# A change to a kernel

A Trainium2 kernel in raw Bass. Each change is traced through the code before it is run; then its result is given, and at the end why.

## The inputs

From the reference program:

~~~python
kernel_name = 'mk_hybrid_d1_jaxref_r8_64d692'
~~~

The reference program's inputs, by name, type and shape:

~~~text
L0_attn_a_x: float32 [16, 256, 128]
L0_attn_a_wq: float32 [128, 128]
L0_attn_a_bq: float32 [128]
L0_attn_a_wk: float32 [128, 128]
L0_attn_a_bk: float32 [128]
L0_attn_a_wv: float32 [128, 128]
L0_attn_a_bv: float32 [128]
L0_attn_a_wo: float32 [128, 128]
L0_attn_a_bo: float32 [128]
L0_attn_b_W_qkv: float32 [128, 384]
L0_attn_b_b_qkv: float32 [384]
L0_attn_b_W_proj: float32 [128, 128]
L0_attn_b_b_proj: float32 [128]
L0_ffn_Wr: float32 [128, 8]
L0_ffn_Wg: float32 [8, 128, 512]
L0_ffn_Wu: float32 [8, 128, 512]
L0_ffn_Wd: float32 [8, 512, 128]
~~~

## The kernel

This version passes the check below. Parts that the changes do not touch are left out, as marked.

~~~python
import math
import struct
from contextlib import ExitStack
import concourse.bass as bass
from concourse import mybir
F32 = mybir.dt.float32
BF16 = mybir.dt.bfloat16
I32 = mybir.dt.int32
ALU = mybir.AluOpType
ACT = mybir.ActivationFunctionType
AX_X = mybir.AxisListType.X
P = 128
B, T, D = 16, 256, 128
H, HD = 16, 8
NBLK = B * T // P
TERMS = 6
ROWS = TERMS * HD
E, HID = 8, 512
HB = HID // P
G = 2
HALF = NBLK // 2
SIZE = (16, 16)
BASE = (0, SIZE[0])
QUADS = (SIZE[0] // 4, SIZE[1] // 4)
TILES = 2 * NBLK + E - 1
OWN = 2 * SIZE[0] + E - 1
EARLY = 2 * SIZE[0] - E + 1
PART = SIZE[1] // 2
OWN_A = 2 * (SIZE[0] + PART) + E - 1
CST_DESC, CST_TILE, CST_HEAD, CST_TRIU = 0, E, E + TILES, E + TILES + P
CST_COLS = CST_TRIU + P
FETCH = 3
EPS = 1e-5
NEG = -3.0e38
MINUS_ONES = struct.unpack("<f", bytes([0x80, 0xBF, 0x80, 0xBF]))[0]
DEPTH_SCALE = float(12.0 ** -0.5)
PCH = 23
MASKED = B - 2
POS = [8 * (h // 8) + 4 * (h % 2) + (h % 8) // 2 for h in range(H)]
RING = 3
RSQRT_MAGIC = float(0x5F3759DF)
def blocks(n):
    return NBLK * (n // G) + BASE[n % G]
def quads(n):
    return blocks(n) // 4
def after(eng, sem, value):
    if isinstance(value, int) and value <= 0:
        return
    eng.wait_ge(sem, value)
class Layer:
    pass
def build(nc, A, out):
    with ExitStack() as ctx:
        def sb(name, shape, dt=F32):
            return ctx.enter_context(nc.sbuf_tensor(name, shape, dt))
        def psum(name):
            return ctx.enter_context(nc.psum_tensor(name, [P, 512], F32))
        def sem(name):
            return ctx.enter_context(nc.semaphore(name))
        def dram(name, shape, dt=F32):
            return nc.dram_tensor(name, shape, dt, kind="Internal").ap()
        psS = [psum("psS0"), psum("psS1")]
        psT = [psum("psT0"), psum("psT1")]
        psO = [psum("psO0"), psum("psO1")]
        psM = psum("psM")
        psN = psum("psN")
        psY = [psN, psO[0]]
        x = sb("x", [P, NBLK, D])
        cst = sb("cst", [P, CST_COLS])
        mean_rstd = sb("mean_rstd", [P, NBLK, 2])
        bn6 = sb("bn6", [P, NBLK, 6])
        nwt = sb("nwt", [P, 3, NBLK])
        ident = sb("ident", [P, P])
        identb = sb("identb", [P, P], BF16)
        trib = sb("trib", [P, P], BF16)
        tritb = sb("tritb", [P, P], BF16)
        ones_row = sb("ones_row", [1, T])
        xs = sb("xs", [P, 2, D])
        xT = [sb(f"xT{r}", [P, T]) for r in range(RING)]
        qk = sb("qk", [P, 2, T])
        rest = sb("rest", [P, 2, T])
        part = sb("part", [P, 2, 3, T], BF16)
        qst = [sb(f"qst{r}", [P, 8, T], BF16) for r in range(RING)]
        kst = [sb(f"kst{r}", [P, 8, T], BF16) for r in range(RING)]
        vp = [sb(f"vp{r}", [P, 2, H, 32]) for r in range(RING)]
        mx3 = sb("mx3", [P, 2, 3, 8])
        mxu = sb("mxu", [P, 2, 2, 8])
        mrow = sb("mrow", [8, 2, T], BF16)
        pT = sb("pT", [P, 8, 512])
        oT = sb("oT", [P, 4, T])
        rden = sb("rden", [P, H])
        on = sb("on", [P, D])
        onT = sb("onT", [P, D])
# ... lines 94 to 98 left out
        prow = sb("prow", [1, 8, H])
        half = sb("half", [1, 2, H])
        scb = [sb(f"scb{r}", [P, 2, H]) for r in range(RING)]
        neg_shift = [sb(f"neg_shift{r}", [8, 2]) for r in range(RING)]
# ... lines 103 to 106 left out
        def gathered(g, pair):
            return pT_rows[:, pair, :] if g == 0 else xn[:, pair, :]
        triu = sb("triu", [P, P], BF16)
        onesb = sb("onesb", [P, P], BF16)
# ... lines 111 to 154 left out
        s_lnA = sem("s_lnA")
        s_const = sem("s_const")
        s_const_dve = sem("s_const_dve")
        s_chain = sem("s_chain")
        s_ln = [sem("s_ln0"), sem("s_ln1"), sem("s_ln2"), sem("s_ln3")]
# ... lines 160 to 177 left out
        def link(ins):
            chain[0] += 1
            ins.then_inc(s_chain, 1)
            nc.vector.wait_ge(s_chain, chain[0])
        SEMS = ["w", "w_vo", "wp", "bcol_ps", "bcol", "xs", "xT_ps", "xT", "qk_ps", "qk", "split", "scr_w", "stack",
# ... lines 183 to 187 left out
        def layer(tag, causal):
            L = Layer()
            L.tag, L.causal = tag, causal
            L.s = {n: sem(f"{tag}_{n}") for n in SEMS}
            L.w_in = sb(f"w_in{tag}", [P, 4, D])
            L.w_perm = sb(f"w_perm{tag}", [P, 2, D])
            L.b_in, L.b_perm = b_in, b_perm
            L.b_wide = sb(f"b_wide{tag}", [P, 2, D])
            L.b_col = sb(f"b_col{tag}", [P, 2])
            L.pe_hook = L.act_hook = L.dve_hook = L.pool_hook = L.sp_hook = None
            return L
        LA = layer("A", True)
        LB = layer("B", False)
        LB.s["pT"] = LB.s["exp"]
        def kcols(L):
            return 384 if L.causal else 512
        def pe_setup(pe, L):
            s = L.s
            pe.wait_ge(s["wp"], 4)
            pe.wait_ge(s_const_dve, 2)
            for o in range(2):
                last = nc.tensor.matmul(psM[:, o:o + 1], L.b_perm[0:1, o, :], ones_row[0:1, 0:1],
                                        start=(o == 0), stop=True, skip_group_check=True)
            last.then_inc(s["bcol_ps"], 1)
        def pe_xT(pe, L, j):
            s = L.s
            after(pe, s["xs"], j + 1)
            if not L.causal:
                after(pe, s["bc"], 2 * (j - 1))
                after(pe, s["row"], 4 * j)
            after(pe, s["v"], j - 2)
            after(pe, s["qk"], 2 * j)
            after(pe, s["bcol"], 1)
            after(pe, s["v_ps"], j - 4)
            for k in range(2):
                last = nc.tensor.transpose(psM[:, k * P:(k + 1) * P], xs[:, k, :], ident[:])
            last.then_inc(s["xT_ps"], 1)
        def pe_qk(pe, L, j):
            s = L.s
            after(pe, s["xT"], j + 1)
            for o in range(2):
                last = nc.tensor.matmul(psM[:, o * T:(o + 1) * T], L.w_perm[:, o, :], xT[j % 3][:],
                                        start=(o == 0), stop=True, skip_group_check=True)
            last.then_inc(s["qk_ps"], 1)
        def pe_qsum(pe, L, j):
            s = L.s
            after(pe, s["col"], 4 * j + 2)
            after(pe, s["v"], j - 1)
            after(pe, s["bc"], 2 * (j - 1))
            nc.tensor.matmul(psM[:, 0:T], head_ones, absq[:],
                             start=True, stop=True, skip_group_check=True).then_inc(s["qsum_ps"], 1)
        def pe_rows(pe, L, j):
            s = L.s
            after(pe, s["col"], 4 * j + 4)
            after(pe, s["qsum"], j + 1)
            for i in range(4):
                last = nc.tensor.transpose(psM[0:1, i * P:(i + 1) * P], st[:, i:i + 1], ident[:])
            last.then_inc(s["row_ps"], 1)
        def pe_step(pe, L, j, c, P_, V_, S_, T_, O_):
# ... lines 247 to 250 left out
            def pv_quad(b, r, q):
# ... lines 252 to 257 left out
                for kb in range(2):
                    for i in range(4):
# ... lines 260 to 263 left out
                            dst, src = (P, T), (T, T + P)
                        else:
                            dst, src = (0, T), (T, 2 * T)
                        o0 = (q % 2) * T
                        last = nc.tensor.matmul(psO[q // 2][32 * i:32 * i + 32, o0 + dst[0]:o0 + dst[1]],
                                                vp[r][:, kb, h, :], pT[:, h % 8, src[0]:src[1]],
                                                start=(kb == 0), stop=(kb == 1), skip_group_check=True)
                last.then_inc(s["PV"], 1)
            def out_transposes(qb):
                for q in range(4):
                    last = nc.tensor.transpose(psN[:, q * P:(q + 1) * P], oT[:, q, qb * P:(qb + 1) * P], ident[:])
                last.then_inc(s["tO_ps"], 1)
            def out_transpose_on(qb):
                after(pe, s["on"], 2 * bO + qb + 1)
                nc.tensor.transpose(psN[:, 0:P], on[:], ident[:]).then_inc(s["onT_ps"], 1)
            def out_project(qb):
                after(pe, s["onT"], 2 * bO + qb + 1)
                nc.tensor.matmul(psN[:, P:2 * P], onT[:], L.w_in[:, 3, :], start=True, stop=True).then_inc(s["y"], 1)
            def max_transposes(b, u):
                for qb in range(2):
                    src = mxu if L.causal else mx3
                    last = nc.tensor.transpose((psM, psN)[u][0:8, qb * P:(qb + 1) * P], src[:, u, qb, :], ident[:])
                last.then_inc(s["mT"], 1)
            for h in range(H):
                par, t = h % 2, h // 2
                r64 = slice(64 * par, 64 * par + ROWS)
                m64 = slice(64 * (1 - par), 64 * (1 - par) + ROWS + 2)
                def scores(half):
                    ps, q_, k_ = psS[par], qst[rS], kst[rS]
                    q0 = slice(half * P, half * P + P)
                    n = P if L.causal and half == 0 else T
                    c0 = (P if L.causal else T) * half
                    return nc.tensor.matmul(ps[:, c0:c0 + n], q_[r64, t, q0], k_[r64, t, 0:n],
                                            start=(half == 0), stop=True, skip_group_check=True)
                def scores_t(half):
                    ps, q_, k_ = psT[1 - par], qst[rT], kst[rT]
                    q0 = P if L.causal and half == 1 else 0
                    c0 = T * half
                    return nc.tensor.matmul(ps[:, c0:c0 + T - q0], k_[m64, t, half * P:half * P + P], q_[m64, t, q0:T],
                                            start=(half == 0 or not L.causal), stop=True, skip_group_check=True)
                if S_:
                    if h == 0:
                        after(pe, s["stack"], 64 * (bS + 1))
                    after(pe, s["mx"], 16 * bS + h - 1)
                    last_s = scores(0)
                if T_:
                    if h % 8 == 0:
                        after(pe, s["mrow"], 32 * (2 * bT + h // 8 + 1))
                    after(pe, s["exp"], 16 * bT + h - 1)
                    last_t = scores_t(0)
                if S_:
                    last_s = scores(1)
                if T_:
                    last_t = scores_t(1)
                    if L.causal and bT >= MASKED:
                        diag = psT[1 - par][:, 0:3 * P].rearrange("p (a k) -> p a k", a=3)[:, 0:3:2, :]
                        last_t = nc.tensor.matmul(diag, identb[:], tritb[:].unsqueeze(1).to_broadcast([P, 2, P]),
                                                  start=False, stop=True, skip_group_check=True)
                    last_t.then_inc(s["ST"], 1)
                if S_ and L.causal:
                    last_s = nc.tensor.matmul(psS[par][:, 0:3 * P].rearrange("p (a k) -> p a k", a=3)[:, 0:3:2, :],
                                              identb[:], trib[:].unsqueeze(1).to_broadcast([P, 2, P]),
                                              start=False, stop=True, skip_group_check=True)
                if S_:
                    last_s.then_inc(s["S"], 1)
                if T_ and h in (5, 9, 13):
                    pv_quad(bT, rT, (h - 5) // 4)
                if h == 1:
                    if T_:
                        after(pe, s["mxu"] if L.causal else s["mx"], (2 if L.causal else 16) * (bT + 1))
                        after(pe, s["x1"], 2 * bO)
                        max_transposes(bT, 1)
                    if O_:
                        pv_quad(bO, rO, 3)
                if h == 1 and S_ and not L.causal:
                    after(pe, s["pool"], PCH * (j - 1))
                    after(pe, s["v"], bS)
                    after(pe, s["row"], 4 * j if P_ else 4 * min(j, B))
                    nc.tensor.matmul(psM[:, 0:2 * H], ones_row[0:1, 0:P],
                                     prow[0:1, 0:2, :].rearrange("p a h -> p (a h)"),
                                     start=True, stop=True, skip_group_check=True)
                    for u in range(2):
                        last = nc.tensor.matmul(psM[0:8, 2 * H + u:2 * H + u + 1],
                                                prow[0:1, 2, 8 * u:8 * u + 8], ones_row[0:1, 0:1],
                                                start=False, stop=True, skip_group_check=True)
                    last.then_inc(s["bc_ps"], 1)
                if h == (2 if L.causal else 3) and P_:
# ... lines 351 to 353 left out
                if h == 12 and V_:
# ... lines 355 to 362 left out
                    for k in range(2):
                        last = nc.tensor.matmul(psM[:, k * P:(k + 1) * P], xT[rS][:, k * P:(k + 1) * P],
                                                L.w_in[:, 2, :], start=(k == 0), stop=True, skip_group_check=True)
                    last.then_inc(s["v_ps"], 1)
                if h == 14 and P_ and not L.causal:
# ... lines 368 to 397 left out
        def act_setup(act, L):
            act.wait_ge(L.s["bcol_ps"], 1)
            nc.scalar.activation(L.b_col[:], psM[:, 0:2], ACT.Copy).then_inc(L.s["bcol"], 1)
            act.wait_ge(L.s["bcol"], 1)
        def act_xT(act, L, j):
            after(act, L.s["xT_ps"], j + 1)
            after(act, L.s["v_ps"], j - 2)
            nc.scalar.activation(xT[j % 3][:], psM[:, 0:T], ACT.Copy).then_inc(L.s["xT"], 1)
        def act_qk(act, L, j, o):
            s = L.s
            after(act, s["qk_ps"], j + 1)
            after(act, s["split"], 4 * j)
            if not L.causal:
                after(act, s["col"], 4 * j)
            nc.scalar.activation(qk[:, o, :], psM[:, o * T:(o + 1) * T], ACT.Identity,
                                 bias=L.b_col[:, o:o + 1]).then_inc(s["qk"], 1)
        def act_abs(act, L, j):
            after(act, L.s["qk"], 2 * j + 2)
            after(act, L.s["qsum_ps"], j)
            nc.scalar.activation(absq[:], qk[:, 0, :], ACT.Abs).then_inc(L.s["col"], 1)
        def act_sum(act, L, j, i):
            s = L.s
            after(act, s["row_ps"], j)
            after(act, s["col"], 4 * j)
            src = (qk[:, 0, :], qk[:, 1, :], xT[j % 3][:])[i - 1]
            if i == 3:
                after(act, s["xT"], j + 1)
            nc.scalar.activation(junk[:, i - 1, :], src, ACT.Square if i == 1 else ACT.Abs,
                                 accum_out=st[:, i:i + 1]).then_inc(s["col"], 1)
        def act_step(act, L, j, c, P_, V_, S_, T_, O_):
# ... lines 428 to 431 left out
            def split_copy(i):
                after(act, s["qk"], 2 * (j + 1))
                after(act, s["scr_w"], 96 * j)
                after(act, s["split"], 4 * j + 2 * i)
                src = qk if i == 0 else rest
                nc.scalar.activation(part[:, :, i, :], src[:], ACT.Copy).then_inc(s["split"], 1)
            def high_max(b, u, ring):
                after(act, s["mT"], 2 * b + u + 1)
                after(act, s["mscr"], 16 * (2 * b + u))
                if L.causal:
                    nc.scalar.activation(mrow[0:8, 0, :], (psM, psN)[u][0:8, 0:T], ACT.Copy).then_inc(s["m1"], 1)
                else:
                    after(act, s["bc"], 2 * (b + 1))
                    nc.scalar.activation(mrow[0:8, 0, :], (psM, psN)[u][0:8, 0:T], ACT.Identity,
                                         bias=neg_shift[ring][0:8, u:u + 1]).then_inc(s["m1"], 1)
            def evac_oT(b, half):
                after(act, s["PV"], 4 * b + 2 * half + 2)
                after(act, s["tO_ps"], 2 * b)
                nc.scalar.activation(oT[:, 2 * half:2 * half + 2, :], psO[half][:].rearrange("p (a t) -> p a t", a=2),
                                     ACT.Copy).then_inc(s["oT"], 1)
            def evac_onT(qb):
                after(act, s["onT_ps"], 2 * bO + qb + 1)
                after(act, s["y"], 2 * bO + qb)
                nc.scalar.activation(onT[:], psN[:, 0:P], ACT.Copy).then_inc(s["onT"], 1)
            for h in range(H):
# ... lines 457 to 472 left out
                if T_:
# ... lines 474 to 476 left out
                    if L.causal:
                        nc.scalar.activation(pT[:, g % 8, 0:cols], psT[g % 2][:, 0:cols], ACT.Exp,
                                             scale=float(HD) ** -0.5).then_inc(s["exp"], 1)
                    else:
                        i = POS[g]
                        r = (c - 3) % 3
                        nc.scalar.activation(pT[:, g % 8, 0:cols], psT[g % 2][:, 0:cols], ACT.Exp,
                                             scale=scb[r][:, 0, i:i + 1],
                                             bias=scb[r][:, 1, i:i + 1]).then_inc(s["exp"], 1)
# ... lines 486 to 493 left out
        def dve_setup(dve, L):
            s = L.s
            dve.wait_ge(s["w"], 16 * 4)
            for o in range(2):
                nc.vector.tensor_copy(L.w_perm[:, o, :].rearrange("p (a t i) -> p a t i", a=2, t=8),
                                      L.w_in[:, o, :].rearrange("p (t a i) -> p a t i", a=2, t=8)).then_inc(s["wp"], 1)
                nc.vector.tensor_copy(L.b_perm[:, o, :].rearrange("p (a t i) -> p a t i", a=2, t=8),
                                      L.b_in[:, o, :].rearrange("p (t a i) -> p a t i", a=2, t=8)).then_inc(s["wp"], 1)
        def dve_xs(dve, L, j):
            after(dve, L.s["xT_ps"], j)
            for k in range(2):
                blk = 2 * j + k
                ins = nc.vector.tensor_scalar(xs[:, k, :].unsqueeze(1), x[:, bass.ds(blk, 1), :],
                                              mean_rstd[:, bass.ds(blk, 1), 0:1].rearrange("p a b -> p (a b)"),
                                              mean_rstd[:, bass.ds(blk, 1), 1:2].rearrange("p a b -> p (a b)"),
                                              ALU.subtract, ALU.mult)
            ins.then_inc(L.s["xs"], 1)
        def dve_seed(dve, L, b):
            s = L.s
            after(dve, s["pool"], PCH * b + 2)
            nc.vector.tensor_scalar(prow[0:1, 6, :].bitcast(I32), prow[0:1, 4, :].bitcast(I32), 1, None,
                                    ALU.logical_shift_right).then_inc(s["seed"], 1)
            after(dve, s["seed"], 2 * b + 1)
            nc.vector.tensor_scalar(prow[0:1, 7, :].bitcast(I32), prow[0:1, 6, :].bitcast(I32), -1.0,
                                    RSQRT_MAGIC, ALU.mult, ALU.add).then_inc(s["seed"], 1)
        def dve_qmax(dve, L, j):
            after(dve, L.s["qsum_ps"], j + 1)
            after(dve, L.s["row_ps"], j)
            nc.vector.tensor_reduce(st[:, 0:1], psM[:, 0:T], AX_X, ALU.max).then_inc(L.s["qsum"], 1)
# ... lines 523 to 535 left out
        def dve_step(dve, L, j, c, P_, V_, S_, T_, O_):
# ... lines 537 to 539 left out
            C_ = not L.causal and 0 <= j - 1 < B
            def split_rest(i):
                after(dve, s["qk"], 2 * (j + 1))
                after(dve, s["split"], 4 * j + 2 * i + 1)
                o = part[:, :, 2, :] if i else rest[:]
                nc.vector.tensor_tensor(out=o, in0=rest[:] if i else qk[:], in1=part[:, :, i, :],
                                        op=ALU.subtract).then_inc(s["split"], 1)
            def low_max(b, u, ring):
                after(dve, s["m1"], 2 * b + u + 1)
                shift = 0.0 if L.causal else neg_shift[ring][0:8, u:u + 1]
                nc.vector.scalar_tensor_tensor(out=mrow[0:8, 1, :], in0=(psM, psN)[u][0:8, 0:T], scalar=shift,
                                               in1=mrow[0:8, 0, :], op0=ALU.add,
                                               op1=ALU.subtract).then_inc(s["m2"], 1)
            def normalise(qb):
                after(dve, s["tO_ps"], 2 * bO + qb + 1)
                after(dve, s["onT_ps"], 2 * bO + qb)
                o4 = psN[:].rearrange("p (h c) -> p h c", c=32)
                nc.vector.reciprocal(rden[:], o4[:, :, HD]).then_inc(s["rden"], 1)
                after(dve, s["rden"], 2 * bO + qb + 1)
                nc.vector.tensor_tensor(out=on[:].rearrange("p (h c) -> p h c", c=HD), in0=o4[:, :, 0:HD],
                                        in1=rden[:].unsqueeze(2).to_broadcast([P, H, HD]),
                                        op=ALU.mult).then_inc(s["on"], 1)
            def residual(qb):
                after(dve, s["y"], 2 * bO + qb + 1)
                after(dve, s["xb"], bO + 1)
                blk = x[:, bass.ds(2 * bO + qb, 1), :]
                nc.vector.tensor_tensor(out=blk, in0=blk, in1=psN[:, P:2 * P].unsqueeze(1),
                                        op=ALU.add).then_inc(s["x1"], 1)
# ... lines 568 to 630 left out
        def pool_xb(pool, L, j):
            after(pool, L.s["xs"], j + 1)
            two = x[:, 2 * j:2 * j + 2, :]
            nc.gpsimd.tensor_tensor(out=two, in0=two, in1=L.b_wide[:, 1, :].unsqueeze(1).to_broadcast([P, 2, D]),
                                    op=ALU.add).then_inc(L.s["xb"], 1)
        def pool_chain(pool, L, b):
# ... lines 637 to 651 left out
            for n, (o, a, b_, op) in enumerate(ops):
                if n > 0:
                    after(pool, s["pool"], PCH * b + n)
                if n == 6:
                    after(pool, s["seed"], 2 * (b + 1))
                nc.gpsimd.tensor_tensor(out=o, in0=a, in1=b_, op=op).then_inc(s["pool"], 1)
        def pool_split(pool, L, j):
            s = L.s
            nothing = zero[:, 0:1].unsqueeze(2).to_broadcast([P, 2, T])
            after(pool, s["qk"], 2 * (j + 1))
            after(pool, s["scr_w"], 96 * j)
            for n, (o, a, b_, op) in enumerate(((part[:, :, 0, :], qk[:], nothing, ALU.add),
                                                (rest[:], qk[:], part[:, :, 0, :], ALU.subtract),
                                                (part[:, :, 1, :], rest[:], nothing, ALU.add),
                                                (part[:, :, 2, :], rest[:], part[:, :, 1, :], ALU.subtract))):
                if n > 0:
                    after(pool, s["split"], 4 * j + n)
                nc.gpsimd.tensor_tensor(out=o, in0=a, in1=b_, op=op).then_inc(s["split"], 1)
        def pool_step(pool, L, j, c, P_, V_, S_, T_, O_):
            s = L.s
# ... lines 672 to 674 left out
            if P_:
# ... lines 676 to 678 left out
                if L.causal and j == 0:
                    for r in range(RING):
                        nc.gpsimd.memset(vp[r][:], 0.0).then_inc(s_mset, 1)
                    pool.wait_ge(s_mset, RING)
                    for r in range(RING):
                        nc.gpsimd.memset(vp[r][:, :, :, HD:HD + 1], 1.0).then_inc(s_mset, 1)
            if not L.causal and 0 <= j - 1 < B:
                pool_chain(pool, L, j - 1)
# ... lines 687 to 692 left out
            if L.causal and T_:
                for h in range(H):
                    after(pool, s["exp"], 16 * bT + h + 1)
                    if bT < MASKED:
                        d = pT[:, (h ^ 1) % 8, 0:384].rearrange("p (a k) -> p a k", a=3)[:, 0:3:2, :]
                        nc.gpsimd.affine_select(out=d, in_=d, compare_op=ALU.is_ge, fill=0.0, base=0,
                                                pattern=[[0, 2], [1, P]], channel_multiplier=-1).then_inc(s["pT"], 1)
                    if L.pool_hook:
                        L.pool_hook(pool, j, h + 1)
        def sp_terms(sp, L, b, o):
# ... lines 703 to 712 left out
            else:
                sp.dma_start(scr_part[1, :, 0:3:2, :], k3[:, 0:1, :].to_broadcast([P, 2, T])).then_inc(s["scr_w"], 16)
                sp.dma_start(scr_part[1, :, 1:4:2, :], k3[:, 0:2, :]).then_inc(s["scr_w"], 16)
                sp.dma_start(scr_part[1, :, 4:6, :], k3[:, 1:3, :]).then_inc(s["scr_w"], 16)
        def sp_stack(sp, L, b, o):
            s, r = L.s, b % 3
            if o == 0:
                after(sp, s["scr_w"], 96 * (b + 1))
                after(sp, s["ST"], 16 * (b - 2))
                after(sp, s_mset, 2 * RING)
            st = (qst, kst)[o]
            for par in range(2):
                sp.dma_start(st[r][64 * par:64 * par + ROWS, :, :],
                             scr_part[o, 64 * par:64 * par + 64].rearrange("(t i) r q -> (i r) t q", t=8)
                             ).then_inc(s["stack"], 16)
        def sp_step(sp, L, j, c, P_, V_, S_, T_, O_):
            s = L.s
            bS, bT = j - 2, j - 3
            def max_rows(b, u, r):
                after(sp, s["m2"], 2 * b + u + 1)
                after(sp, s["mrow"], 32 * (2 * b + u))
                sp.dma_start(scr_m[u], mrow[:]).then_inc(s["mscr"], 16)
                after(sp, s["mscr"], 16 * (2 * b + u + 1))
                for par in range(2):
                    sp.dma_start(qst[r][64 * par + ROWS:64 * par + ROWS + 2, 4 * u:4 * u + 4, :],
                                 scr_m[u, 4 * par:4 * par + 4].rearrange("t k q -> k t q")).then_inc(s["mrow"], 16)
            def beside(point):
                if L.sp_hook:
                    L.sp_hook(sp, j, point)
# ... lines 742 to 756 left out
        def pipeline(step, eng, L, first=0):
            def flags(j):
                return [0 <= j < B] + [0 <= j - d < B for d in (2, 2, 3, 4)]
            for j in range(first, B + 4):
                step(eng, L, j, j % 3, *flags(j))
        def dve_ln_moments(dve, lo, hi):
            for k in range(lo, hi):
                ins = nc.vector.bn_stats(bn6[:, k, :], x[:, k, :])
            link(ins)
            for k in range(lo, hi):
                ins = nc.vector.bn_aggr(mean_rstd[:, k, :], bn6[:, k, :])
            link(ins)
        def dve_ln_stats(dve, lo, hi, done):
            dve_ln_moments(dve, lo, hi)
            dve_ln_root(lo, hi, done)
        def dve_ln_root(lo, hi, done):
            ve, y, a = (nwt[:, i, lo:hi] for i in range(3))
            link(nc.vector.tensor_scalar(ve, mean_rstd[:, lo:hi, 1], EPS, None, ALU.add))
            rsqrt(ve, y, a)
            nc.vector.tensor_copy(mean_rstd[:, lo:hi, 1], y).then_inc(done, 1)
        def rsqrt(v, y, a):
            link(nc.vector.tensor_scalar(a.bitcast(I32), v.bitcast(I32), 1, None, ALU.logical_shift_right))
            link(nc.vector.tensor_scalar(y.bitcast(I32), a.bitcast(I32), -1.0, RSQRT_MAGIC, ALU.mult, ALU.add))
            for _ in range(3):
                link(nc.vector.scalar_tensor_tensor(out=a, in0=y, scalar=-0.5, in1=y, op0=ALU.mult, op1=ALU.mult))
                link(nc.vector.tensor_tensor(out=a, in0=a, in1=v, op=ALU.mult))
                link(nc.vector.scalar_tensor_tensor(out=y, in0=a, scalar=1.5, in1=y, op0=ALU.add, op1=ALU.mult))
        def tiles_done(p, l, count):
            return 16 * (l * ((TILES + 1 - p) // 2) + (count + 1 - p) // 2)
        def ffn_over(eng, l):
            eng.wait_ge(f_sem["y"], TILES * (l + 1))
            for i in range(2):
                eng.wait_ge(f_st[i], tiles_done(i, l, TILES))
        LG_COPIES = (0, 1, 3, 4)
        def logit_bank(n, i):
            return psO[0] if n % G == 1 and i < QUADS[1] - 1 else psO[1]
        def token_bank(n, i):
            return psO[1] if n % G == 1 and i == QUADS[1] - 1 else psM
        def count_bank(n):
            return psO[1] if n % G == 1 else psM
        AHEAD = TILES - 10
        AHEAD_XS = (AHEAD, AHEAD + 2)
        AHEAD_XT = (AHEAD + 1, AHEAD + 6)
        AHEAD_QK = (AHEAD + 2, AHEAD + 7)
        AHEAD_ABS = (AHEAD + 3, AHEAD + 8)
        AHEAD_QSUM = (AHEAD + 4, AHEAD + 9)
        AHEAD_ROWS = (AHEAD + 5, AHEAD + 10)
        ROUTE_LN, ROUTE_T, ROUTE_PICK, ROUTE_CNT, ROUTE_BASE, ROUTE_SLOT = 0, 1, 2, 3, 4, 5
# ... lines 805 to 818 left out
        def dve_tokens(dve, n, lo, hi):
            for k in range(lo, hi):
                nc.vector.tensor_scalar(xn[:, k, :], x[:, k, :], mean_rstd[:, k, 0:1], mean_rstd[:, k, 1:2],
                                        ALU.subtract, ALU.mult).then_inc(r_sem["xn"], 1)
        def pe_tokens(pe, n, i):
            g, r = n % G, r_sem
            pe.wait_ge(r["xn"], blocks(n) + 4 * i + 4)
            if i > 0:
                pe.wait_ge(r["T"], quads(n) + i)
            for m in range(4):
                last = nc.tensor.transpose(token_bank(n, i)[:, m * P:(m + 1) * P],
                                           xn[:, BASE[g] + 4 * i + m, :], ident[:])
            last.then_inc(r["T_ps"], 1)
        def pe_logits(pe, n, i):
            r = r_sem
            pe.wait_ge(r["T"], quads(n) + i + 1)
            for m in range(4):
                k = 4 * i + m
                last = nc.tensor.matmul(logit_bank(n, i)[:, E * k:E * k + E], xnT[i % 4][:, m * P:(m + 1) * P], wr[:],
                                        start=True, stop=True, skip_group_check=True)
            last.then_inc(r["lg_ps"], 1)
# ... lines 840 to 870 left out
        def act_tokens(act, n, i):
            r = r_sem
            act.wait_ge(r["T_ps"], quads(n) + i + 1)
            after(act, r["lg_ps"], quads(n) + max(i - 3, 0))
            nc.scalar.activation(xnT[i % 4][:], token_bank(n, i)[:], ACT.Copy).then_inc(r["T"], 1)
        def act_weights(act, n):
            r = r_sem
            act.wait_ge(r["d12"], n + 1)
            size = SIZE[n % G]
            nc.scalar.activation(e1[:, 0:size], v12[:, 2, 0:size], ACT.Exp).then_inc(r["e12"], 1)
# ... lines 881 to 895 left out
        def dve_counts(dve, n):
            r = r_sem
            dve.wait_ge(r["cnt_ps"], n + 1)
            size = SIZE[n % G]
            nc.vector.tensor_copy(counts[:, 0:size + 2, :].rearrange("p k e -> p (k e)"),
                                  count_bank(n)[:, 0:(size + 2) * E]).then_inc(r["cnt"], 1)
            dve.wait_ge(r["cnt"], n + 1)
        def dve_logits(dve, n, lo, hi, count):
            r = r_sem
            dve.wait_ge(r["lg_ps"], quads(n) + hi)
            c0, c1 = 4 * E * lo, 4 * E * hi
            nc.vector.tensor_copy(lg[:].rearrange("p k e -> p (k e)")[:, c0:c1],
                                  logit_bank(n, hi - 1)[:, c0:c1]).then_inc(r["lg"], 1)
            dve.wait_ge(r["lg"], count)
        def dve_route(dve, l, k):
# ... lines 911 to 953 left out
        def dve_picked(dve, n):
            size = SIZE[n % G]
            nc.vector.tensor_tensor(out=pickb[:, 0:size, :], in0=pick[0][:, 0:size, :], in1=pick[1][:, 0:size, :],
                                    op=ALU.add).then_inc(r_sem["pickb"], 1)
            nc.vector.tensor_tensor(out=v12[:, 2, 0:size], in0=v12[:, 1, 0:size], in1=v12[:, 0, 0:size],
                                    op=ALU.subtract).then_inc(r_sem["d12"], 1)
# ... lines 960 to 968 left out
            def each(a):
                return a.unsqueeze(1).to_broadcast(shape)
# ... lines 971 to 1042 left out
            def passed(end, lo, hi):
                n_ = hi - lo
                link(nc.vector.tensor_tensor(
                    out=cmpt[:, 0:n_, :], in0=ends[0:1, end, :].unsqueeze(1).to_broadcast([1, n_, E]),
                    in1=cst[0:1, CST_TILE + lo:CST_TILE + hi].unsqueeze(2).to_broadcast([1, n_, E]), op=ALU.is_le))
                link(nc.vector.tensor_reduce(tef[:, lo:hi], cmpt[:, 0:n_, :], AX_X, ALU.add))
            def tables(lo, hi):
                e = tef[:, lo:hi]
                link(nc.vector.tensor_scalar(e, e, float(E - 1), float(P), ALU.min, ALU.mult))
                nc.vector.tensor_copy(te_row[:, lo:hi], e)
                link(nc.vector.tensor_scalar(tem[:, lo:hi], e, float(HB), None, ALU.mult))
                nc.vector.tensor_copy(te[:, lo:hi], tem[:, lo:hi]).then_inc(r["slots"], 1)
# ... lines 1055 to 1074 left out
        def pool_scatter(pool, n, pair):
            g, k, i = n % G, pair // 2, pair % 2
            if pair == 0:
                pool.wait_ge(r_sem["slots"], 2 * n + 1)
            nc.gpsimd.indirect_dma_start(
                xg, bass.IndirectOffsetOnAxis(ap=slot[g][:, i, k:k + 1], axis=0),
                xn[:, BASE[g] + k, :], None).then_inc(r_scat[g], 16)
# ... lines 1082 to 1114 left out
        def dve_add_expert(g, k, i):
            blk = x[:, BASE[g] + k, :]
            nc.vector.scalar_tensor_tensor(out=blk, in0=gathered(g, 2 * k + i), scalar=wgt[g][:, i, k:k + 1],
                                           in1=blk, op0=ALU.mult, op1=ALU.add).then_inc(r_sem["x"], 1)
        def dve_combine_0(dve, l, k):
            if k % 4 == 0:
                dve.wait_ge(r_gat[k // 4], 16 * 8 * (l + 1))
            dve_add_expert(0, k, 0)
            dve.wait_ge(r_sem["x"], 2 * (NBLK * l + k) + 1)
            dve_add_expert(0, k, 1)
        def dve_combine_1(dve, l, q):
            dve.wait_ge(r_gat[QUADS[0] + q], 16 * 8 * (l + 1))
            for i in range(2):
                for k in range(4 * q, 4 * q + 4):
                    dve_add_expert(1, k, i)
                dve.wait_ge(r_sem["x"], 2 * blocks(2 * l + 1) + 8 * q + 4 * (i + 1))
        def tile_loop(step, eng, l, before=None, behind=None):
            for k in range(TILES + 3):
                if before is not None:
                    before(eng, l, k)
                step(eng, l, k, k % 2)
                if behind is not None:
                    behind(eng, l, k)
        def live(k, d):
            return 0 <= k + d < TILES
        def expert(eng, l, t):
            if t == EARLY:
                eng.wait_ge(r_sem["slots"], 4 * l + 4)
            return eng.value_load(te[0:1, t:t + 1], min_val=0, max_val=(E - 1) * HID)
        def pe_tile(pe, l, k, p):
            f, n0 = f_sem, l * TILES
            def tokens(t):
# ... lines 1147 to 1149 left out
                for b in range(2 if l == 0 else 0):
# ... lines 1151 to 1156 left out
                    if t == AHEAD_ROWS[b] + 2:
                        after(pe, LB.s["row"], 4 * (b + 1))
                nc.tensor.transpose(psM[:, 0:P], xin[i][:], ident[:]).then_inc(f["T_ps"], 1)
            if k == 0:
                tokens(0)
# ... lines 1162 to 1196 left out
        def act_tile(act, l, k, p):
            f, n0 = f_sem, l * TILES
            def tokens(t):
                after(act, f["T_ps"], n0 + t + 1)
                after(act, f["u"], n0 + t - FETCH + 1)
                nc.scalar.activation(xTt[(n0 + t) % FETCH][:], psM[:, 0:P], ACT.Copy).then_inc(f["xT"], 1)
# ... lines 1203 to 1206 left out
            if live(k, 0):
                after(act, f["g"], n0 + k + 1)
                after(act, f["h"], n0 + k - 1)
                nc.scalar.activation(sg[p][:], psS[p][:], ACT.Silu).then_inc(f["silu"], 1)
            if live(k, 2):
                tokens(k + 2)
# ... lines 1213 to 1218 left out
        def dve_tile(dve, l, k, p):
            f, n0 = f_sem, l * TILES
            if live(k, -3):
                after(dve, f["y_ps"], n0 + k - 2)
                after(dve, f_st[1 - p], tiles_done(1 - p, l, k - 3))
                nc.vector.tensor_copy(ysb[1 - p][:], psY[1 - p][:, 0:P]).then_inc(f["y"], 1)
            if live(k, 0):
                after(dve, f["silu"], n0 + k + 1)
                after(dve, f["u"], n0 + k + 1)
                after(dve, f["y_ps"], n0 + k - 2)
                nc.vector.tensor_tensor(out=hT[(n0 + k) % FETCH][:].rearrange("p a c -> p (a c)"), in0=sg[p][:],
                                        in1=psT[p][:], op=ALU.mult).then_inc(f["h"], 1)
        def sp_gate(sp, l, t):
            n = l * TILES + t
            if t == EARLY:
                sp.wait_ge(r_sem["slots"], 4 * l + 4)
            row0 = sp.value_load(te_row[0:1, t:t + 1], min_val=0, max_val=(E - 1) * P)
            after(sp, f_sem["g"], n - FETCH + 1)
            sp.dma_start(wgc[n % FETCH][:], A["L0_ffn_Wg"].rearrange("e c h -> (e c) h")[bass.ds(row0, P), :]
                         ).then_inc(f_wg[n % FETCH], 16)
            after(sp, f_sem["u"], n - FETCH + 1)
            sp.dma_start(wuc[n % FETCH][:], A["L0_ffn_Wu"].rearrange("e c h -> (e c) h")[bass.ds(row0, P), :]
                         ).then_inc(f_wu[n % FETCH], 16)
        def sp_load(sp, l, t):
            n = l * TILES + t
            after(sp, f_sem["T_ps"], n - FETCH + 1)
            sp.dma_start(xin[n % FETCH][:], xg[t * P:(t + 1) * P, :]).then_inc(f_ld[n % FETCH], 16)
        def sp_tile(sp, l, k, p):
            if live(k, 3):
                sp_load(sp, l, k + 3)
            if live(k, 2):
                sp_gate(sp, l, k + 2)
            if live(k, -3):
                row0 = (k - 3) * P
                after(sp, f_sem["y"], l * TILES + k - 2)
                sp.dma_start(eo[row0:row0 + P, :], ysb[1 - p][:]).then_inc(f_st[1 - p], 16)
        block = ctx.enter_context(nc.Block())
        def load_layer(sp, L, weights, biases):
            for i, (w, b) in enumerate(zip(weights, biases)):
                done = L.s["w"] if i < 2 else L.s["w_vo"]
                sp.dma_start(L.w_in[:, i, :], w).then_inc(done, 16)
                row_ = b.rearrange("(a n) -> a n", a=1)
                sp.dma_start(L.b_in[0:1, i, :] if i < 2 else L.b_wide[:, i - 2, :],
                             row_ if i < 2 else row_.to_broadcast([P, D])).then_inc(done, 16)
        def sp_ffn(sp, l):
            def dispatched(g):
                sp.wait_ge(r_scat[g], 16 * 2 * SIZE[g] * (l + 1))
# ... lines 1266 to 1282 left out
        FIRST_SCATTERS = [(16, h) for h in range(6, H + 1, 2)]
        FIRST_SCATTERS += [(17, h) for h in range(1, H + 1) if h % 3 > 0]
        FIRST_SCATTERS += [(18, h) for h in range(1, H + 1) if h % 4 > 0]
        def pool_beside(l):
            s = (LA, LB)[l].s
            def hook(pool, j, h):
# ... lines 1289 to 1301 left out
                if l == 1 and j in (14, 15) and h == H:
                    pool.wait_ge(s_ln[2], 1)
                    for k in range((j - 14) * SIZE[0] // 2, (j - 13) * SIZE[0] // 2):
                        nc.gpsimd.tensor_scalar(xn[:, k, :], x[:, k, :], mean_rstd[:, k, 0:1], mean_rstd[:, k, 1:2],
                                                ALU.subtract, ALU.mult).then_inc(r_sem["xn"], 1)
                if l == 1 and j in (17, 18) and h == 0:
                    for i in range(H):
                        pool.wait_ge(s["exp"], 16 * (j - 3) + i + 1)
                        pool_scatter(pool, 2, 16 * (j - 17) + i)
            return hook
        def sp_beside(sp, j, point):
            if j == 5:
# ... lines 1314 to 1316 left out
            if j == 6:
# ... lines 1318 to 1325 left out
                sp.dma_start(LB.b_in[0:1, point, :] if point < 2 else LB.b_wide[:, point - 2, :],
                             row_ if point < 2 else row_.to_broadcast([P, D])).then_inc(done, 16)
                if point == 0:
                    sp.dma_start(wr[:], A["L0_ffn_Wr"]).then_inc(s_wffn, 16)
            if j in (13, 14):
                sp.wait_ge(s_zero, 1)
                part8 = 4 * (j - 13) + point
                t0, t1 = (TILES * part8 // 8, TILES * (part8 + 1) // 8)
                sp.dma_start(xg.rearrange("(t p) d -> p t d", p=P)[:, t0:t1, :],
                             zero[:].unsqueeze(1).to_broadcast([P, t1 - t0, D])).then_inc(s_zfill, 16)
        def pe_beside(l):
            L, n = (LA, LB)[l], 2 * l
            def hook(pe, j, h):
# ... lines 1339 to 1394 left out
                if l == 0 and j == 19 and h == 10:
                    pe.wait_ge(r_sem["slots"], 2)
                    pe.wait_ge(r_sem["T"], quads(1) + 3)
                    pe_setup(pe, LB)
            return hook
        def act_beside(l):
            FIRST = ((14, 15), (15, 0), (15, 1), (15, 4))
            def hook(act, j, h):
# ... lines 1403 to 1412 left out
                if l == 0 and j == 19 and h == 14:
                    act_setup(act, LB)
            return hook
        def dve_beside(l):
            n = 2 * l
            def hook(dve, j, h):
# ... lines 1419 to 1427 left out
                if l == 0 and j == 1 and h == 15:
                    dve.wait_ge(s_mset, 2 * RING)
                    nc.vector.memset(half[0:1, 0, :], -0.5).then_inc(s_half, 1)
                    nc.vector.memset(half[0:1, 1, :], 1.5).then_inc(s_half, 1)
                    dve.wait_ge(s_cst, 16)
                    nc.vector.memset(onesb[:], 1.0).then_inc(s_half, 1)
# ... lines 1434 to 1482 left out
                if l == 0 and j == 18 and h == 15:
                    dve_setup(dve, LB)
            return hook
        LA.sp_hook = sp_beside
        for l, L in enumerate((LA, LB)):
# ... lines 1488 to 1511 left out
        def _(sp):
            sp.dma_start(x[:, 0:4, :], x_dram[:, 0:4, :]).then_inc(s_xin, 16)
            load_layer(sp, LA, [A["L0_attn_a_w" + c] for c in "qkvo"], [A["L0_attn_a_b" + c] for c in "qkvo"])
            sp.dma_start(x[:, 4:HALF, :], x_dram[:, 4:HALF, :]).then_inc(s_xrest, 16)
            sp.dma_start(x[:, HALF:, :], x_dram[:, HALF:, :]).then_inc(s_xlast, 16)
            sp.dma_start(cst[:], A["const"]).then_inc(s_cst, 16)
            pipeline(sp_step, sp, LA)
            sp_ffn(sp, 0)
            pipeline(sp_step, sp, LB, 2)
            sp_ffn(sp, 1)
            for lo, hi in ((0, HALF),) + tuple((k, k + 4) for k in range(HALF, NBLK, 4)):
                sp.wait_ge(r_sem["x"], 2 * (NBLK + hi))
                sp.dma_start(out_dram[:, lo:hi, :], x[:, lo:hi, :]).then_inc(s_out, 16)
            sp.wait_ge(s_out, 16 * 5)
        @block.gpsimd
        def _(pool):
            nc.gpsimd.memset(ident[:], 0.0).then_inc(s_const, 1)
            nc.gpsimd.memset(trib[:], 0.0).then_inc(s_const, 1)
            nc.gpsimd.memset(tritb[:], 0.0).then_inc(s_const, 1)
            pool.wait_ge(s_const, 3)
            nc.gpsimd.affine_select(out=ident[:], in_=ident[:], compare_op=ALU.not_equal, fill=1.0, base=0,
                                    pattern=[[-1, P]], channel_multiplier=1).then_inc(s_const, 1)
            nc.gpsimd.affine_select(out=trib[:], in_=trib[:], compare_op=ALU.is_ge, fill=NEG, base=0,
                                    pattern=[[-1, P]], channel_multiplier=1).then_inc(s_const, 1)
            nc.gpsimd.affine_select(out=tritb[:], in_=tritb[:], compare_op=ALU.is_ge, fill=NEG, base=0,
                                    pattern=[[1, P]], channel_multiplier=-1).then_inc(s_const, 1)
            for r in range(RING):
                if r == 0:
                    nc.gpsimd.memset(zero[:], 0.0).then_inc(s_zero, 1)
                ins = nc.gpsimd.memset(kst[r][:].rearrange("p t q -> p (t q)").bitcast(F32), MINUS_ONES)
            pipeline(pool_step, pool, LA)
            pool_ffn(pool, 0)
            pool.wait_ge(s_half, 2)
            pipeline(pool_step, pool, LB, 2)
            pool_ffn(pool, 1)
            for pair in range(2 * PART, 2 * SIZE[1]):
                pool_gather(pool, 3, pair)
        @block.scalar
        def _(act):
            act_setup(act, LA)
            pipeline(act_step, act, LA)
            for l in range(2):
                tile_loop(act_tile, act, l, before=act_route)
                act_weights(act, 2 * l + 1)
                if l == 0:
                    ffn_over(act, 0)
                    act.wait_ge(r_sem["x"], 2 * HALF)
                    pipeline(act_step, act, LB, 2)
        @block.vector
        def _(dve):
            nc.vector.memset(ones_row[:], 1.0).then_inc(s_const_dve, 1)
            dve.wait_ge(s_xin, 16)
            dve_ln_stats(dve, 0, 4, s_lnA)
            dve.wait_ge(s_lnA, 1)
            dve.wait_ge(s_const, 6)
            nc.vector.tensor_copy(identb[:], ident[:]).then_inc(s_const_dve, 1)
            dve_setup(dve, LA)
            pipeline(dve_step, dve, LA)
            for l in range(2):
                dve.wait_ge(r_sem["slots"], 4 * l + 2)
                tile_loop(dve_tile, dve, l, before=dve_route, behind=dve_behind)
                if l == 0:
                    pipeline(dve_step, dve, LB, 2)
            dve_route_part(dve, 3, 2)
            for q in range(QUADS[1]):
                dve_combine_1(dve, 1, q)
        @block.tensor
        def _(pe):
            pe.wait_ge(s_const, 6)
            pe_setup(pe, LA)
            pipeline(pe_step, pe, LA)
            for l in range(2):
                s = (LA, LB)[l].s
                pe.wait_ge(s["exp"], 16 * B)
                pe.wait_ge(s["mx"], 16 * B)
                pe.wait_ge(r_sem["slots"], 4 * l + 2)
                pe.wait_ge(LB.s["bcol"], 1)
                tile_loop(pe_tile, pe, l, before=pe_route)
                if l == 0:
                    ffn_over(pe, 0)
                    pipeline(pe_step, pe, LB, 2)
def constants():
    import numpy as np
    c = np.zeros((P, CST_COLS), np.float32)
    c[:, CST_DESC:CST_DESC + E] = E - np.arange(E)
    c[:, CST_TILE:CST_TILE + TILES] = P * np.arange(TILES)
    p = np.arange(P)
    c[:, CST_HEAD:CST_HEAD + P] = p[:, None] // HD == p[None, :] // HD
    c[:, CST_TRIU:CST_TRIU + P] = p[:, None] < p[None, :]
    return c
_INS = ['L0_attn_a_x', 'L0_attn_a_wq', 'L0_attn_a_bq', 'L0_attn_a_wk', 'L0_attn_a_bk', 'L0_attn_a_wv',
        'L0_attn_a_bv', 'L0_attn_a_wo', 'L0_attn_a_bo', 'L0_attn_b_W_qkv', 'L0_attn_b_b_qkv',
        'L0_attn_b_W_proj', 'L0_attn_b_b_proj', 'L0_ffn_Wr', 'L0_ffn_Wg', 'L0_ffn_Wu', 'L0_ffn_Wd']
_OUTS = [((16, 256, 128), 'float32')]
def kernel(**inputs):
# ... lines 1607 to 1609 left out
    from concourse.bass_utils import run_bass_kernel_spmd as _run
    nc = _bacc.Bacc("TRN2", target_bir_lowering=False, num_devices=1)
    arrays, args = {}, {}
    for name in _INS:
        a = _np.ascontiguousarray(inputs[name])
        arrays[f"in_{name}"] = a
        args[name] = nc.dram_tensor(f"in_{name}", a.shape, _mybir.dt.from_np(a.dtype), kind="ExternalInput").ap()
    arrays["in_const"] = constants()
    args["const"] = nc.dram_tensor("in_const", (P, CST_COLS), F32, kind="ExternalInput").ap()
    shape, dtype = _OUTS[0]
    out = nc.dram_tensor("out_0", shape, _mybir.dt.from_np(_np.dtype(dtype)), kind="ExternalOutput").ap()
    build(nc, args, out)
    r = _run(nc, [arrays], core_ids=[0])
    return r.results[0]["out_0"]
~~~

## The check

Each version is built for the chip and then run in the instruction-level simulator with its race detector on. The run must end, and the outputs must be finite and agree with the reference within bounds. A version can fail by a data race, a semaphore race, a deadlock, NaN or inf, wrong values, a read of memory that it has not written, or a refusal by the build. The simulator fills memory that was never written with NaN and refuses most reads of bytes that still belong to an earlier tile. The race detector takes semaphore waits and drains, with what follows from them, as order. Queue order serves between TensorE's matmuls and transposes, except in the row-tile case below; on another engine it does not order a compute instruction's write after an earlier compute instruction's read, whatever the distance. It also counts as data races, when nothing orders them, two engines on one PSUM bank and 32-partition quadrant, reads included; two matmuls from different row tiles of one tiling mode into one bank and quadrant; and two Pool instructions in which different Q7 cores both read or both write the same 16 partitions, the cores being counted from each operand's start partition. A wait on an engine's compute instruction covers its earlier compute instructions. Most reads of SBUF or PSUM bytes last written under another tensor's name are refused, padding included.

## Change 1, to the kernel above

~~~diff
--- before.py
+++ after.py
@@ -10,6 +10,7 @@
 ACT = mybir.ActivationFunctionType
 AX_X = mybir.AxisListType.X
 P = 128
+HALF_P = P // 2
 B, T, D = 16, 256, 128
 H, HD = 16, 8
 NBLK = B * T // P
@@ -72,6 +73,7 @@
         nwt = sb("nwt", [P, 3, NBLK])
         ident = sb("ident", [P, P])
         identb = sb("identb", [P, P], BF16)
+        identx = sb("identx", [P, P], BF16)
         trib = sb("trib", [P, P], BF16)
         tritb = sb("tritb", [P, P], BF16)
         ones_row = sb("ones_row", [1, T])
@@ -204,7 +206,7 @@
         def pe_setup(pe, L):
             s = L.s
             pe.wait_ge(s["wp"], 4)
-            pe.wait_ge(s_const_dve, 2)
+            pe.wait_ge(s_const_dve, 4)
             for o in range(2):
                 last = nc.tensor.matmul(psM[:, o:o + 1], L.b_perm[0:1, o, :], ones_row[0:1, 0:1],
                                         start=(o == 0), stop=True, skip_group_check=True)
@@ -279,6 +281,13 @@
             def out_project(qb):
                 after(pe, s["onT"], 2 * bO + qb + 1)
                 nc.tensor.matmul(psN[:, P:2 * P], onT[:], L.w_in[:, 3, :], start=True, stop=True).then_inc(s["y"], 1)
+            def mask_half(bank, group, half, tri, t0, c0, n):
+                rows = slice(HALF_P * group, HALF_P * group + HALF_P)
+                select = identb if half == group else identx
+                diag = bank[:, 0:3 * P].rearrange("p (a k) -> p a k", a=3)[:, 0:3:2, c0:c0 + n]
+                return nc.tensor.matmul(diag, select[rows, :],
+                                        tri[rows, t0:t0 + n].unsqueeze(1).to_broadcast([HALF_P, 2, n]),
+                                        start=False, stop=True, skip_group_check=True)
             def max_transposes(b, u):
                 for qb in range(2):
                     src = mxu if L.causal else mx3
@@ -316,14 +325,12 @@
                 if T_:
                     last_t = scores_t(1)
                     if L.causal and bT >= MASKED:
-                        diag = psT[1 - par][:, 0:3 * P].rearrange("p (a k) -> p a k", a=3)[:, 0:3:2, :]
-                        last_t = nc.tensor.matmul(diag, identb[:], tritb[:].unsqueeze(1).to_broadcast([P, 2, P]),
-                                                  start=False, stop=True, skip_group_check=True)
+                        last_t = mask_half(psT[1 - par], 1 - par, 0, tritb, HALF_P, 0, HALF_P)
+                        last_t = mask_half(psT[1 - par], 1 - par, 1, tritb, 0, 0, P)
                     last_t.then_inc(s["ST"], 1)
                 if S_ and L.causal:
-                    last_s = nc.tensor.matmul(psS[par][:, 0:3 * P].rearrange("p (a k) -> p a k", a=3)[:, 0:3:2, :],
-                                              identb[:], trib[:].unsqueeze(1).to_broadcast([P, 2, P]),
-                                              start=False, stop=True, skip_group_check=True)
+                    last_s = mask_half(psS[par], par, 0, trib, 0, 0, P)
+                    last_s = mask_half(psS[par], par, 1, trib, 0, HALF_P, HALF_P)
                 if S_:
                     last_s.then_inc(s["S"], 1)
                 if T_ and h in (5, 9, 13):
@@ -1531,10 +1538,14 @@
             pool.wait_ge(s_const, 3)
             nc.gpsimd.affine_select(out=ident[:], in_=ident[:], compare_op=ALU.not_equal, fill=1.0, base=0,
                                     pattern=[[-1, P]], channel_multiplier=1).then_inc(s_const, 1)
-            nc.gpsimd.affine_select(out=trib[:], in_=trib[:], compare_op=ALU.is_ge, fill=NEG, base=0,
-                                    pattern=[[-1, P]], channel_multiplier=1).then_inc(s_const, 1)
-            nc.gpsimd.affine_select(out=tritb[:], in_=tritb[:], compare_op=ALU.is_ge, fill=NEG, base=0,
-                                    pattern=[[1, P]], channel_multiplier=-1).then_inc(s_const, 1)
+            for group in range(2):
+                rows = slice(HALF_P * group, HALF_P * group + HALF_P)
+                pool.wait_ge(s_const, 4 + 2 * group)
+                nc.gpsimd.affine_select(out=trib[rows, :], in_=trib[rows, :], compare_op=ALU.is_ge, fill=NEG, base=0,
+                                        pattern=[[-1, P]], channel_multiplier=1).then_inc(s_const, 1)
+                nc.gpsimd.affine_select(out=tritb[rows, :], in_=tritb[rows, :], compare_op=ALU.is_ge, fill=NEG,
+                                        base=-HALF_P, pattern=[[1, P]], channel_multiplier=-1).then_inc(s_const, 1)
+            pool.wait_ge(s_const, 8)
             for r in range(RING):
                 if r == 0:
                     nc.gpsimd.memset(zero[:], 0.0).then_inc(s_zero, 1)
@@ -1563,8 +1574,10 @@
             dve.wait_ge(s_xin, 16)
             dve_ln_stats(dve, 0, 4, s_lnA)
             dve.wait_ge(s_lnA, 1)
-            dve.wait_ge(s_const, 6)
+            dve.wait_ge(s_const, 8)
             nc.vector.tensor_copy(identb[:], ident[:]).then_inc(s_const_dve, 1)
+            nc.vector.tensor_copy(identx[:, 0:HALF_P], ident[:, HALF_P:P]).then_inc(s_const_dve, 1)
+            nc.vector.tensor_copy(identx[:, HALF_P:P], ident[:, 0:HALF_P]).then_inc(s_const_dve, 1)
             dve_setup(dve, LA)
             pipeline(dve_step, dve, LA)
             for l in range(2):
@@ -1577,7 +1590,7 @@
                 dve_combine_1(dve, 1, q)
         @block.tensor
         def _(pe):
-            pe.wait_ge(s_const, 6)
+            pe.wait_ge(s_const, 8)
             pe_setup(pe, LA)
             pipeline(pe_step, pe, LA)
             for l in range(2):
~~~

### Trace

1. Hunks in order.
- `HALF_P = 64`.
- New SBUF tensor `identx` [128,128] bf16, 256 B per partition.
- `pe_setup`: wait on `s_const_dve` goes from 2 to 4.
- New `mask_half`: a 64-row matmul with `start=False` into psS/psT columns `c0:c0+n` of blocks 0 and 2, reading `identb`/`identx`, `trib`/`tritb`.
- The two full mask matmuls become four `mask_half` calls; `ST` and `S` increments sit on the last of each pair.
- Pool: `trib` and `tritb` selects split into two 64-partition groups, `tritb` with `base=-64`; new waits on `s_const`.
- DVE: wait `s_const` 8, two copies into `identx`.
- PE: wait `s_const` 8.

2. Semaphore counts. `s_const`: three memsets give 3, `ident` select 4, group 0 gives 6, group 1 gives 8. Pool waits 3, 4, 6, 8; DVE and PE wait 8. All reachable. All increments come from Pool, and each waited value is the total of everything issued before the wait, so one set of increments meets it. `s_const_dve`: `ones_row` 1, `identb` 2, two `identx` copies 4. PE waits 4, the total, before any mask matmul. `identx` is written whole (columns 0:64 and 64:128, all partitions) from `ident`, complete at `s_const` 8.

3. Pool cores. Do two Pool instructions touch the same partitions from different cores without order? Cores count from the operand's start partition. The memset of `trib[:]` writes partitions 64-127 with cores 4-7; the group 1 select writes them with cores 0-3. `pool.wait_ge(s_const, 3)` and `wait_ge(s_const, 6)` lie between. Within a group the two selects use the same start partition and different tensors. Across groups: `ident` select (full) is covered by wait 4 before group 0; group 0 by wait 6; group 1 by wait 8 before the full-width memsets of `zero` and `kst`. Every change of start partition has a wait before it.

4. Contents of the triangles. The passing `trib` keeps 0 where p − col ≥ 0 and fills NEG elsewhere, which fixes the sign convention. The Trainium skill does not say whether the channel of `affine_select` counts from the operand's start. The two readings:
- Relative, i = 0..63: both groups hold `trib[i,c]` = 0 for c ≤ i, and `tritb[i,c]` = 0 for c ≥ i + 64.
- Absolute: group 1 would hold p = 64 + i instead, and the masks for `par = 1` would be wrong.
The code carries base 0 and −64 for both groups, so it needs the relative reading. An instruction carries a start address and a channel count, and the check counts cores from the start partition; both fit the relative reading.

5. `select`. Output partition m receives Σ_k select[k,m]·tri[k,·]. `identx[p,c]` = 1 for c = p − 64 (c < 64) or c = p + 64.
- group 0, half 0: `identb[0:64]` sends row i to m = i.
- group 0, half 1: `identx[0:64]` sends row i to m = 64 + i.
- group 1, half 1: `identb[64:128]` sends row 64 + i to m = 64 + i.
- group 1, half 0: `identx[64:128]` sends row 64 + i to m = i.
So `half` picks the output partitions in each case; the other 64 partitions receive sums of 0·NEG = 0.

6. S mask, wanted NEG where key c > query m.
- half 0, `t0=0, c0=0, n=128`: m = i, NEG for c > i. Correct, columns 64-127 all NEG.
- half 1, `t0=0, c0=64, n=64`: m = 64 + i, column 64 + t gets NEG for t > i, which is c > m. Columns 0-63 need no mask.
Each element gets NEG at most once, so −3e38 is never doubled into −inf.

7. T mask, wanted 0 where query c ≥ key m.
- half 0, `t0=64, c0=0, n=64`: column c reads `tritb[i, 64+c]`, 0 for c ≥ i. Columns 64-127 need no mask for m < 64.
- half 1, `t0=0, c0=0, n=128`: m = 64 + i, 0 for c ≥ 64 + i. Correct.
The first call adds to partitions 0-63 only and the second to 64-127 only. It runs for bT = 14, 15.

8. Accumulation bits. Causal `scores(0)` writes columns 0:128 with `start=True`, `scores(1)` writes 128:384; `scores_t` writes 0:256 and 256:384. All have 128 output partitions. The masks address 0:128 and 256:384 or parts of them, so the bits are set and `start=False` adds. No `start=True` on the same bank falls in between.

9. Row tiles. Do two row tiles write one bank? `ROWS` = 48; `r64` starts at 64·par, 48 rows; `m64` starts at 64·(1−par), 50 rows. For h = 0: psS[0] from rows 0.., masks group `par` = 0, rows 0:64; psT[1] from rows 64.., masks group 1, rows 64:128. For h = 1: psS[1] and its masks at 64; psT[0] and its masks at 0. For h = 15 the same as h = 1. Bank psS[x] and psT[x] only ever see row tile 64·x from scores and masks, which `rows = slice(HALF_P * group, ...)` ensures. Both operands of `mask_half` start at the same partition, as the Trainium skill's page "TensorE: Matmul & The Clock Gate" requires of the tile position.

10. Completion order. `ST` is incremented by the last psT mask, `S` by the last psS mask, each in the same row tile as the earlier writers of that bank, so queue order covers them. Across tiles: in the passing code a 128-row matmul closed each `S` step; now none does. Readers waiting on `S` read psS[par]; `ST` for bT < 14 already came from a tiled matmul. The same page states that matmuls complete in program order, and a wait on an engine's compute instruction covers its earlier compute instructions. Neighbours `pv_quad` and `max_transposes` write psO, psM, psN, other banks. Reuse of psS and psT stays behind `after(pe, s["mx"], ...)` and `after(pe, s["exp"], ...)`, unchanged. The reader in `dve_step` and the waits of the one in `act_step` are left out.

11. Legality. Output [128, 2, n] fp32, at most 256 columns in one bank; moving operand [64, 2, n] bf16 with a zero step, stationary [64, 128] bf16. Offsets are element-aligned. The DVE copies have one SBUF input from partition 0. SBUF growth is 256 B per partition; the total cannot be formed from the printed lines.

12. Weighing. No deadlock, uninitialised read or unordered access follows from the printed lines, and the mask arithmetic is right under the relative channel count. The chief residual risk is wrong values if the channel is absolute (step 4). The riskiest new access is the 64-row mask accumulating into a scores bank; `rows = slice(HALF_P * group, HALF_P * group + HALF_P)` with `group` equal to the bank index closes it. The forecast is a pass.

Verdict before the run: it passes the check (chance of passing: 80 in 100).

### Result

The version passed the check. It also gave the right result on a Trainium2 chip.

## Why change 1 passed

A near version failed with a data race:

~~~text
RaceCondition: Serialization hazard (Pool instruction with Q7 core 4 reading SBUF partitions 64-79 then Pool instruction with Q7 core 0 reading SBUF partitions 64-79): the earlier instruction is Pool instruction #9 and engine Pool is only synchronized with Pool instructions through #7 when the current instruction issues; two Q7 cores both reading, or both writing, the same 16 SBUF partitions at the same time can corrupt data and hang the Pool engine (seen on trn2 hardware). Make the Pool engine wait for the earlier instruction's completion before it issues the current one.
Earlier instruction:
[cut]
~~~

From that version to this one:

~~~diff
--- before.py
+++ after.py
@@ -1541,8 +1541,10 @@
             for group in range(2):
                 rows = slice(HALF_P * group, HALF_P * group + HALF_P)
+                pool.wait_ge(s_const, 4 + 2 * group)
                 nc.gpsimd.affine_select(out=trib[rows, :], in_=trib[rows, :], compare_op=ALU.is_ge, fill=NEG, base=0,
                                         pattern=[[-1, P]], channel_multiplier=1).then_inc(s_const, 1)
                 nc.gpsimd.affine_select(out=tritb[rows, :], in_=tritb[rows, :], compare_op=ALU.is_ge, fill=NEG,
                                         base=-HALF_P, pattern=[[1, P]], channel_multiplier=-1).then_inc(s_const, 1)
+            pool.wait_ge(s_const, 8)
             for r in range(RING):
                 if r == 0:
~~~

The change could most easily have broken in the Pool set-up, where the group 1 selects now start at partition 64. The deciding rule comes from the message: two Q7 cores must not both read, or both write, the same 16 partitions unordered, whatever the tensor. Cores count from the operand's start partition. The Trainium skill's page "GPSIMD Engine Reference" adds that consecutive Pool instructions are no barrier between cores.

The message's pair follows from the code: the full-width `ident` select (core 4 reads partitions 64-79; #9) is the only earlier Pool instruction that reads those partitions, and the group 1 select on `trib[rows, :]` is the first in which core 0 reads them. "Through #7" fits the memsets covered by `pool.wait_ge(s_const, 3)`.

`pool.wait_ge(s_const, 4 + 2 * group)` closes it: 4 covers the `ident` select, and 6 covers group 0 as well, before group 1 issues. `pool.wait_ge(s_const, 8)` orders group 1's writes of partitions 64-127 (cores 0-3) before the `zero` and `kst` memsets write them with cores 4-7; dropping only that wait is not run.

In the original kernel the three selects also ran back to back without a wait. All started at partition 0, so each partition kept one core. The chip run gave the right result; the message says the unordered form can corrupt data and hang Pool on trn2.

The trace in hindsight. Step 3 decided it, following each Pool wait (3, 4, 6, 8). Step 12 ranked the row-tile mask riskiest; the near version failed on the Pool cores instead.

Step 4, "the masks for `par = 1` would be wrong", is false for `tritb`: its rows 64:128 serve group `1 - par` = 1, so `par` = 0. Step 10, "a 128-row matmul closed each `S` step", holds only for the causal layer; in `LB` a 48-row `scores` matmul already incremented `S`.

Step 4's relative channel count was a guess; the chip result settles it, since an absolute count would fill `tritb` rows 64:128 wholly with NEG. Step 10 left the reader in `dve_step` and the waits of the one in `act_step` unseen.

To carry over. When a full-width Pool instruction is split into partition groups with a non-zero start, work out which Q7 core touches each 16 partitions, counted from the start partition. Check for a completion wait against the neighbouring Pool instructions before and after, even those on other tensors.
